# A change to a kernel

A Trainium2 kernel in Tile for eight cores. Each change is traced through the code before it is run; then its result is given, and at the end why.

## The inputs

From the reference program:

~~~python
kernel_name = 'mk_cond_resid_d2_seqx_r4_e79297'
~~~

The reference program's inputs, by name, type and shape, before any split over the cores:

~~~text
x: bfloat16 [128, 64, 256]
cond_2048: bfloat16 [128, 512]
L0_cond_W_in: bfloat16 [1024, 256]
L0_cond_W_conv: bfloat16 [512, 1, 4]
L0_cond_b_conv: bfloat16 [512]
L0_cond_ln_g: bfloat16 [512]
L0_cond_ln_b: bfloat16 [512]
L0_cond_W_xproj: bfloat16 [48, 512]
L0_cond_W_dt: bfloat16 [16, 16]
L0_cond_b_dt: bfloat16 [16]
L0_cond_A_log: bfloat16 [16]
L0_cond_D: bfloat16 [512]
L0_cond_W_out: bfloat16 [256, 512]
L1_cond_q_weight: bfloat16 [256, 256]
L1_cond_k_weight: bfloat16 [256, 256]
L1_cond_v_weight: bfloat16 [256, 256]
L1_cond_w_weight: bfloat16 [256, 256]
L1_cond_u_weight: bfloat16 [256, 256]
~~~

## The kernel

This version passes the check below. Parts that the changes do not touch are left out, as marked.

~~~python
from contextlib import ExitStack
import numpy as np
import concourse.bass as bass
from concourse import mybir
from concourse.act_funcs import IDENTITY_SAT15_5
from concourse.dve_ops import TENSOR_ADD_SAT
F32 = mybir.dt.float32
F16 = mybir.dt.float16
BF = mybir.dt.bfloat16
AF = mybir.ActivationFunctionType
ALU = mybir.AluOpType
AX = mybir.AxisListType
PSUM = bass.MemoryType.PSUM
DBG = False
B3 = ("core_a", "core_b", "hbm")
def input_shard_spec():
    return {"x": (B3, None, None), "cond_2048": (B3, None)}
def host_constants():
    eye = np.eye(128, dtype=np.float32)
    tokb = np.arange(128) % 8
    tokt = np.arange(128) // 8
    mask8 = (tokb[:, None, None] == np.arange(8)[None, :, None]).astype(np.float32)
# ... lines 23 to 52 left out
    def __init__(self, caps=None, start=None):
        self.ops, self.caps, self.start = {}, caps or {}, start or {}
    def add(self, key, eng, dur, deps, prio, fn, take=None, free=None, ready=0.0):
        self.ops[key] = (eng, dur, [d for d in deps if d is not None], prio, fn, take, free, ready)
# ... lines 57 to 62 left out
        def level(k):
            if k not in lev:
                eng, dur = self.ops[k][:2]
                lev[k] = dur + max([level(u) + lag for u in users[k]] + [self.ops[k][3]])
            return lev[k]
# ... lines 68 to 110 left out
def kernel(tc, ins, outs):
# ... lines 112 to 114 left out
    V, S, T, G, Y = nc.vector, nc.scalar, nc.tensor, nc.gpsimd, nc.sync
# ... lines 116 to 119 left out
    scr = nc.dram_tensor("wuscr", [16, 512], F16)
    scrX = nc.dram_tensor("x1scr", [16, 64, 256], F16)
    def row(name):
        return ins[name][:].rearrange("(o d) -> o d", o=1)
    es = ExitStack()
    P = es.enter_context(tc.tile_pool(name="persist", bufs=1))
    esS = ExitStack()
    PS = esS.enter_context(tc.tile_pool(name="scanp", bufs=1))
    esA = ExitStack()
    PA = esA.enter_context(tc.tile_pool(name="pha", bufs=1))
    k32 = P.tile([128, 172], F32, name="k32")
    k16 = P.tile([128, 1216], F16, name="k16")
    win = PA.tile([128, 8, 256], BF, name="win")
    wc = PA.tile([128, 4, 4], BF, name="wc")
    wv = ins["L0_cond_W_in"][:, :].rearrange("(c p) i -> p c i", p=128)
    G.dma_start(out=k16[:], in_=d16[:, :])
    Y.dma_start(out=win[:, 0:4], in_=wv[:, 0:4])
    S.dma_start(out=wc[:], in_=ins["L0_cond_W_conv"][:, :, :].rearrange("(c p) o k -> p c (o k)", p=128))
    xt = [[P.tile([128, 256], BF, name=f"xt{s}{k}") for k in range(4)] for s in range(2)]
    def load_x(eng, s, k):
        eng.dma_start(out=xt[s][k][:], in_=x[8 * s:8 * s + 8, 16 * k:16 * k + 16, :].rearrange("b t i -> t b i"))
    load_x(S, 0, 0)
    load_x(Y, 1, 0)
    temb = PA.tile([64, 512], BF, name="temb")
    S.dma_start(out=temb[:], in_=cond[:, :].unsqueeze(0).broadcast_to([4, 16, 512]))
    load_x(Y, 0, 1)
    bconv = PA.tile([128, 512], BF, name="bconv")
    G.dma_start(out=bconv[64:65, :], in_=row("L0_cond_b_conv"))
    load_x(Y, 1, 1)
    wx = PA.tile([48, 512], BF, name="wx")
    wx3 = PA.tile([16, 512], BF, name="wx3")
    wdt = PA.tile([16, 16], BF, name="wdt")
    G.dma_start(out=wx[:], in_=ins["L0_cond_W_xproj"][:, :])
    G.dma_start(out=wx3[:], in_=ins["L0_cond_W_xproj"][32:48, :])
    G.dma_start(out=wdt[:], in_=ins["L0_cond_W_dt"][:, :])
    lng = PA.tile([128, 512], BF, name="lng")
    lnb = PA.tile([128, 512], BF, name="lnb")
    Y.dma_start(out=lng[:], in_=row("L0_cond_ln_g").broadcast_to([128, 512]))
    Y.dma_start(out=lnb[:], in_=row("L0_cond_ln_b").broadcast_to([128, 512]))
    bdtA = PA.tile([128, 2, 16], BF, name="bdtA")
    G.dma_start(out=bdtA[:, 0, :], in_=row("L0_cond_b_dt").broadcast_to([128, 16]))
    G.dma_start(out=bdtA[:, 1, :], in_=row("L0_cond_A_log").broadcast_to([128, 16]))
    G.dma_start(out=k32[:], in_=d32[:, :])
# ... lines 163 to 175 left out
    Dcol = PA.tile([128, 4], BF, name="Dcol")
    G.dma_start(out=Dcol[:], in_=ins["L0_cond_D"][:].rearrange("(c p) -> p c", p=128))
    wo = PA.tile([128, 2, 512], BF, name="wo")
    wat = PA.tile([128, 5, 2, 256], BF, name="wat")
    for i, nm in enumerate(("q", "k", "v", "w", "u")):
        Y.dma_start(out=wat[:, i], in_=ins[f"L1_cond_{nm}_weight"][:, :].rearrange("(c p) i -> p c i", p=128))
    s12 = PA.tile([16, 512], BF, name="s12")
    Y.dma_start(out=s12[:], in_=cond[:, :])
    Y.dma_start(out=wo[:], in_=ins["L0_cond_W_out"][:, :].rearrange("(c p) i -> p c i", p=128))
    s1rep = P.tile([128, 2, 256], BF, name="s1rep")
    for s in range(2):
        Y.dma_start(out=s1rep[:, s, :], in_=cond[8 * s:8 * s + 8, 0:256].unsqueeze(0).broadcast_to([16, 8, 256]))
    ohrt = P.tile([128, 2, 512], F16, name="ohrt")
    V.memset(ohrt[:], 0.0)
    Y.dma_start(out=ohrt[0:16], in_=dohr[:, :].rearrange("p (r c) -> p r c", r=2))
    woT = P.tile([128, 4, 256], BF, name="woT")
    waT = P.tile([128, 5, 2, 256], BF, name="waT")
    qs = P.tile([128, 2, 16], F32, name="qs")
    vs = P.tile([128, 2, 16], F32, name="vs")
    wurep = P.tile([128, 8, 512], F16, name="wurep")
    qT = P.tile([128, 2, 2, 8, 64], F16, name="qT")
    km = P.tile([128, 2, 4, 2, 8, 64], F16, name="km")
    vsT = P.tile([128, 2, 2, 8, 64], F16, name="vsT")
    vd = P.tile([128, 16, 272], F16, name="vd")
    x1n = P.tile([128, 8, 256], F16, name="x1n")
    nhalf = P.tile([128, 2], F32, name="nhalf")
    V.memset(nhalf[:], -0.5)
    half = P.tile([128, 2], F32, name="half")
    V.memset(half[:], 0.5)
    zero16 = P.tile([128, 16], F32, name="zero16")
    V.memset(zero16[:], 0.0)
    xlT = P.tile([128, 2, 2, 8, 64], F16, name="xlT")
    mTs = [P.tile([128, 128], F16, name=f"mT{i}") for i in range(2)]
    for m in mTs:
        G.memset(m[:], 0.0)
    gT = PS.tile([128, 4, 2, 512], F16, name="gT")
    xnT = PS.tile([128, 4, 2, 512], F16, name="xnT")
    diagD = PS.tile([128, 4, 128], F16, name="diagD")
    xn = [[PS.tile([128, 512], F16, name=f"xn{s}{k}") for k in range(4)] for s in range(2)]
    Sst = [[None] * 4 for s in range(2)]
    Cb = [[PS.tile([128, 16, 8], F16, name=f"Cb{s}{k}") for k in range(4)] for s in range(2)]
    a1T = [PS.tile([128, 16], F32, name=f"a1T{k}") for k in range(4)]
    Pc = [PS.tile([128, 16], F32, name=f"Pc{k}") for k in range(4)]
    iP = [PS.tile([128, 16], F32, name=f"iP{k}") for k in range(4)]
    Lp = [PS.tile([128, 2, 16], F32, name=f"Lp{k}") for k in range(4)]
    yg = [(P if k == 3 else PS).tile([128, 4, 2, 128], F16, name=f"yg{k}") for k in range(4)]
    Irep = PS.tile([128, 128, 16], F16, name="Irep")
    bd = [PS.tile([128, 2, 16], F16, name=f"bd{k}") for k in range(4)]
    xT = PA.tile([128, 2, 2, 536], BF, name="xT")
    V.memset(xT[:, :, :, 0:24], 0.0)
    R = PA.tile([128, 512], F16, name="R")
    V.memset(R[:], 0.0)
    wcT = PA.tile([128, 2, 4, 512], BF, name="wcT")
    wgT = PA.tile([128, 2, 512], BF, name="wgT")
    wxT = PA.tile([128, 4, 48], F16, name="wxT")
    winT = PA.tile([128, 2, 512], BF, name="winT")
    cbc = PA.tile([128, 4, 512], BF, name="cbc")
    psA_es = ExitStack()
    ps = psA_es.enter_context(tc.tile_pool(name="psA", bufs=4, space=PSUM))
    wk = esA.enter_context(tc.tile_pool(name="wkA", bufs=3))
    man = es.enter_context(tc.manual_schedule(engines={mybir.EngineType.PE, mybir.EngineType.Activation, mybir.EngineType.DVE, mybir.EngineType.Pool}))
    Ibf = P.tile([128, 128], BF, name="Ibf")
    V.tensor_copy(Ibf[:], I16)
    pw = ps.tile([4, 512], BF, name="sm", bufs=1)
    for c in range(4):
        T.transpose(pw[:, c * 128:(c + 1) * 128], wc[:, c, :], Ibf[:])
    wcT4 = wk.tile([4, 512], F16, name="wcT4", bufs=1)
    V.tensor_copy(wcT4[:], pw[:])
    for lag in range(4):
        pb = ps.tile([128, 512], F32, name="xc", bufs=3)
        T.matmul(pb[:], lhsT=oh4[:, (3 - lag) * 128:(4 - lag) * 128], rhs=wcT4[:], start=True, stop=True)
        S.copy(cbc[:, lag, :], pb[:])
    pt = ps.tile([128, 2, 512], BF, name="tp", bufs=2)
# ... lines 249 to 255 left out
    def prep_xp(k, s):
        pt = pts["x", k, s] = ps.tile([128, 2, 128], BF, name="tp", bufs=2)
        for kc in range(2):
            T.transpose(pt[:, kc, :], xt[s][k][:, kc * 128:(kc + 1) * 128], Ibf[:])
    def prep_xc(k, s):
        S.copy(xT[:, :, s, 24 + 128 * k:152 + 128 * k], pts["x", k, s][:])
# ... lines 262 to 264 left out
    pc = ps.tile([64, 512], F32, name="pp", bufs=1)
# ... lines 266 to 270 left out
    def op(key, eng, dur, deps, tail=-50.0, **kw):
        def deco(f):
            add(key, eng, dur, deps, tail, f, **kw)
            return f
        return deco
# ... lines 276 to 281 left out
    def _():
        px = pts["mx"] = ps.tile([128, 4, 48], BF, name="cb", bufs=1)
        for c in range(4):
            T.transpose(px[:, c, :], wx[:, c * 128:(c + 1) * 128], Ibf[0:48, 0:48])
    @op("mxc", "DVE", 0.13, ["mx"], free="mx")
    def _():
        V.tensor_copy(wxT[:, :, 0:32], pts["mx"][:, :, 0:32])
    wdtT = wk.tile([16, 16], BF, name="wdtT", bufs=1)
    @op("md", "PE", 0.1, [], take="sm")
    def _():
        pts["md"] = ps.tile([16, 16], BF, name="sm", bufs=1)
        T.transpose(pts["md"][:], wdt[:], Ibf[0:16, 0:16])
    @op("mdc", "DVE", 0.07, ["md"], free="md")
    def _():
        V.tensor_copy(wdtT[:], pts["md"][:])
    @op("m2", "PE", 0.1, ["mdc"], take="sm")
    def _():
        pd2 = pts["m2"] = ps.tile([128, 4, 16], F32, name="sm", bufs=1)
        for c in range(4):
            T.matmul(pd2[:, c, :], lhsT=wx3[:, c * 128:(c + 1) * 128], rhs=wdtT[:], start=True, stop=True)
    @op("m2c", "DVE", 0.13, ["m2"], free="m2")
    def _():
        V.tensor_copy(wxT[:, :, 32:48], pts["m2"][:])
    @op("pg", "PE", 0.55, [], take="tp")
    def _():
        pt = pts["pg"] = ps.tile([128, 2, 512], BF, name="tp", bufs=2)
        for c in range(4):
            for kc in range(2):
                T.transpose(pt[:, kc, c * 128:(c + 1) * 128], win[:, 4 + c, kc * 128:(kc + 1) * 128], Ibf[:])
    @op("pgc", "ACT", 0.9, ["pg"], free="pg")
    def _():
        S.copy(wgT[:], pts["pg"][:])
    negA = PS.tile([128, 16], F32, name="negA")
    @op("negt", "ACT", 0.12, [])
    def _():
        S.activation(negA[:], bdtA[:, 1, :], AF.Tanh)
    @op("negs", "DVE", 0.08, ["negt"])
    def _():
        V.tensor_scalar(out=negA[:], in0=negA[:], scalar1=-0.01, scalar2=None, op0=ALU.mult)
    @op("irep", "POOL", 4.4, [])
    def _():
        G.tensor_copy(Irep[:], I16.unsqueeze(2).broadcast_to([128, 128, 16]))
    @op("diag", "DVE", 0.8, [])
    def _():
        Dc32 = wk.tile([128, 4], F32, name="Dc32", bufs=1)
        V.tensor_copy(Dc32[:], Dcol[:])
        for c in range(4):
            V.tensor_scalar(out=diagD[:, c], in0=I16, scalar1=Dc32[:, c:c + 1], scalar2=None, op0=ALU.mult)
    def conv_p(k, s):
        xc = xcs[k, s] = ps.tile([128, 512], F32, name="xc", bufs=3)
        first = True
        for lag in range(4):
            for kc in range(2):
                o = (16 * k + 3 - lag) * 8
                T.matmul(xc[:], lhsT=xT[:, kc, s, o:o + 128], rhs=wcT[:, kc, lag, :], start=first, stop=False)
                first = False
        T.matmul(xc[:], lhsT=selt[:, s, min(k, 1), :], rhs=R[:], start=False, stop=True)
    def conv_a(k, s):
        xs = xss[k, s] = wk.tile([128, 512], F16, name=f"xs{s}", bufs=3)
        S.activation(xs[:], xcs[k, s][:], AF.Silu)
    mvs = [wk.tile([128, 2, 2], F32, name=f"mv{k}", bufs=1) for k in K4]
    rss = [wk.tile([128, 2], F32, name=f"rs{k}", bufs=1) for k in K4]
    sss = [PS.tile([128, 2], F32, name=f"ss{k}") for k in K4]
    cs = {}
    def bn_s(k, s):
        st = wk.tile([128, 6], F32, name=f"st{k}{s}", bufs=1)
        V.bn_stats(st[:], xss[k, s][:])
        V.bn_aggr(mvs[k][:, s, :], st[:])
    def bn_v(k):
        V.tensor_scalar(out=rss[k][:], in0=mvs[k][:, :, 1], scalar1=1e-5, scalar2=None, op0=ALU.add)
    def bn_w(k):
        G.tensor_tensor(out=rss[k][:], in0=rss[k][:], in1=nhalf[:], op=ALU.pow)
    def nrm1(k, s):
        xh = xhs[k, s] = wk.tile([128, 512], F16, name=f"xh{s}", bufs=2)
        V.tensor_scalar(out=xh[:], in0=xss[k, s][:], scalar1=mvs[k][:, s, 0:1], scalar2=rss[k][:, s:s + 1], op0=ALU.subtract, op1=ALU.mult)
    def nrm2(k, s):
        V.tensor_tensor(out=xhs[k, s][:], in0=xhs[k, s][:], in1=lng[:], op=ALU.mult)
    def nrm3(k, s):
        V.tensor_tensor(out=xn[s][k][:], in0=xhs[k, s][:], in1=lnb[:], op=ALU.add)
    def sqr(k, s):
        junk = PS.tile([128, 512], F16, name="junk", bufs=1)
        S.activation(junk[:], xn[s][k][:], AF.Square, accum_out=sss[k][:, s:s + 1])
    def tr_p(k, s):
        ptx = pts["t", k, s] = ps.tile([128, 4, 128], F16, name="tp", bufs=2)
        for c in range(4):
            T.transpose(ptx[:, c, :], xn[s][k][:, c * 128:(c + 1) * 128], I16)
    def tr_c(k, s):
        S.copy(xnT[:, :, s, k * 128:(k + 1) * 128], pts["t", k, s][:])
    def xp_p(k):
        pp = pts["p", k] = ps.tile([128, 2, 48], F32, name="pp", bufs=1)
        for s in range(2):
            for c in range(4):
                T.matmul(pp[:, s, :], lhsT=xnT[:, c, s, k * 128:(k + 1) * 128], rhs=wxT[:, c, :], start=(c == 0), stop=(c == 3))
    for k in K4:
        cs[k] = {"a": PS.tile([128, 2, 16], F32, name=f"a{k}"), "pc": PS.tile([128, 2, 48], F32, name=f"pc{k}"),
                 "Ec": PS.tile([128, 2, 8, 16], F16, name=f"Ec{k}"), "bd32": PS.tile([128, 2, 16], F32, name=f"bd32{k}")}
    def xp_c(k):
        V.tensor_copy(cs[k]["pc"][:], pts["p", k][:])
    def xp_b(k):
        V.tensor_tensor(out=cs[k]["a"][:], in0=cs[k]["pc"][:, :, 32:48], in1=bdtA[:, 0:1, :].broadcast_to([128, 2, 16]), op=ALU.add)
    def xp_t(k):
        S.activation(cs[k]["a"][:], cs[k]["a"][:], AF.Tanh)
    def xp_e(k):
        for s in range(2):
            G.tensor_tensor(out=cs[k]["Ec"][:, s], in0=cs[k]["pc"][:, s, 16:32].unsqueeze(1).broadcast_to([128, 8, 16]), in1=m8, op=ALU.mult)
    def nm_d(k):
        nm = cs[k]["nm"] = PS.tile([128, 2], F32, name=f"nm{k}")
        V.tensor_scalar(out=nm[:], in0=sss[k][:], scalar1=1.0, scalar2=None, op0=ALU.min)
    def nm_g(k):
        nm = cs[k]["nm"]
        G.tensor_tensor(out=nm[:], in0=nm[:], in1=half[:], op=ALU.pow)
        G.tensor_tensor(out=cs[k]["bd32"][:], in0=cs[k]["pc"][:, :, 0:16], in1=nm[:].unsqueeze(2).broadcast_to([128, 2, 16]), op=ALU.mult)
    def c1_a(k):
        d = cs[k]
        a = d["a"]
        V.tensor_tensor(out=a[:], in0=a[:], in1=negA[:].unsqueeze(1).broadcast_to([128, 2, 16]), op=ALU.mult)
        V.tensor_scalar(out=a[:], in0=a[:], scalar1=1.0, scalar2=None, op0=ALU.add)
        Ea = d["Ea"] = PS.tile([128, 2, 8, 16], F32, name="Ea", bufs=2)
        for s in range(2):
            V.tensor_tensor(out=Ea[:, s], in0=m8, in1=a[:, s, :].unsqueeze(1).broadcast_to([128, 8, 16]), op=ALU.mult)
    def c1_p(k, tag="sm"):
        d = cs[k]
        pa = d["pa"] = ps.tile([128, 2, 16], F32, name=tag, bufs=1)
        for s in range(2):
            T.matmul(pa[:, s, :], lhsT=d["Ea"][:, s].rearrange("p b n -> p (b n)"), rhs=selT32, start=True, stop=True)
    def c1_b(k):
        d = cs[k]
        ra = PS.tile([128, 16], F32, name="ra", bufs=2)
        V.reciprocal(ra[:], d["a"][:, 1, :])
        V.scalar_tensor_tensor(out=bd[k][:, 1, :], in0=d["bd32"][:, 1, :], scalar=1.55, in1=ra[:], op0=ALU.mult, op1=ALU.mult)
    def c1_c(k):
        pa = cs[k]["pa"]
        V.tensor_tensor_scan(out=Pc[k][:], data0=pa[:, 0, :], data1=zero16[:], initial=(1.0 if k == 0 else Pc[k - 1][:, 15:16]),
                             op0=ALU.mult, op1=ALU.add)
        V.tensor_copy(a1T[k][:], pa[:, 1, :])
        V.reciprocal(iP[k][:], Pc[k][:])
    def c1_d(k):
        Fi = cs[k]["Fi"] = PS.tile([128, 16, 8], F32, name="Fi", bufs=2)
        V.tensor_tensor(out=Fi[:], in0=iP[k][:].unsqueeze(2).broadcast_to([128, 16, 8]), in1=mbn.unsqueeze(1).broadcast_to([128, 16, 8]), op=ALU.mult)
    def c1_q(k, tag="cb"):
        d = cs[k]
        pcb = d["pcb"] = ps.tile([128, 2, 16, 8], F16, name=tag, bufs=1)
        for s in range(2):
            T.transpose(pcb[:, s].rearrange("p t b -> p (t b)"), d["Ec"][:, s].rearrange("p b n -> p (b n)"), I16)
    def c1_e(k):
        pcb = cs[k]["pcb"]
        V.tensor_tensor(out=Cb[0][k][:], in0=pcb[:, 0], in1=Pc[k][:].unsqueeze(2).broadcast_to([128, 16, 8]), op=ALU.mult)
        V.tensor_scalar(out=Cb[1][k][:], in0=pcb[:, 1], scalar1=1.0 / 1.55, scalar2=None, op0=ALU.mult)
    def c1_l(k):
        V.tensor_scalar(out=Lp[k][:, 0, :], in0=iP[k][:], scalar1=10.0, scalar2=None, op0=ALU.mult)
        V.tensor_scalar(out=Lp[k][:, 1, :], in0=iP[k][:], scalar1=-10.0, scalar2=None, op0=ALU.mult)
    def c2_p(k, tag="sm"):
        pit = cs[k]["pit"] = ps.tile([128, 16], F32, name=tag, bufs=1)
        T.matmul(pit[:], lhsT=cs[k]["Fi"][:].rearrange("p t b -> p (t b)"), rhs=nsel, start=True, stop=True)
    def c2_d(k):
        V.tensor_tensor(out=bd[k][:, 0, :], in0=cs[k]["bd32"][:, 0, :], in1=cs[k]["pit"][:], op=ALU.mult)
    def build(k, eng, ss=(1, 0)):
        for s in ss:
            Sst[s][k] = PS.tile([128, 16, 128], F16, name=f"S{s}", bufs=4)
            sv = Sst[s][k][:].rearrange("p t (b n) -> p (t b) n", n=16)
            nch = 4 if eng is G else 1
            w = 128 // nch
            for q in range(nch):
                r = slice(q * w, (q + 1) * w)
                eng.tensor_tensor(out=sv[:, r], in0=Irep[:, r], in1=bd[k][:, s, :].unsqueeze(1).broadcast_to([128, w, 16]), op=ALU.mult)
    for s in range(2):
        Sst[s][0] = PS.tile([128, 16, 128], F16, name=f"S{s}", bufs=4)
    def build0(s, q):
        sv = Sst[s][0][:].rearrange("p t (b n) -> p (t b) n", n=16)
        r = slice(32 * q, 32 * q + 32)
        V.tensor_tensor(out=sv[:, r], in0=Irep[:, r], in1=bd[0][:, s, :].unsqueeze(1).broadcast_to([128, 32, 16]), op=ALU.mult)
    def gate_p(s, c):
        pg = pts["g", s, c] = ps.tile([128, 512], F32, name="xc", bufs=3)
        for kc in range(2):
            T.matmul(pg[:], lhsT=wgT[:, kc, c * 128:(c + 1) * 128], rhs=xT[:, kc, s, 24:536], start=(kc == 0), stop=(kc == 1))
    def gate_a(s, c):
        S.activation(gT[:, c, s, :], pts["g", s, c][:], AF.Silu)
    dc = wk.tile([128, 5, 32], F32, name="dc", bufs=1)
    wsq = wk.tile([128, 5, 512], BF, name="wsq", bufs=1)
    sT = wk.tile([128, 4, 16], F32, name="sT", bufs=1)
    sq = wk.tile([128, 4, 16], BF, name="sq", bufs=1)
    dcw = wk.tile([128, 4, 16], F16, name="dcw", bufs=1)
    wu16 = wk.tile([16, 512], F16, name="wu16", bufs=1)
    @op("ss", "PE", 0.2, [], take="pp", ready=3.0)
    def _():
        psq = pts["ss"] = ps.tile([128, 4, 16], BF, name="pp", bufs=1)
        for c in range(4):
            T.transpose(psq[:, c, :], s12[:, c * 128:(c + 1) * 128], Ibf[0:16, 0:16])
    @op("ssc", "DVE", 0.4, ["ss"], free="ss")
    def _():
        V.tensor_copy(sT[:], pts["ss"][:])
        V.tensor_tensor(out=sq[:], in0=sT[:], in1=sT[:], op=ALU.mult)
    @op("so", "PE", 0.53, [], take="tp", ready=4.0)
    def _():
        pt = pts["so"] = ps.tile([128, 4, 256], BF, name="tp", bufs=2)
        for c in range(2):
            for d in range(4):
                T.transpose(pt[:, d, c * 128:(c + 1) * 128], wo[:, c, d * 128:(d + 1) * 128], Ibf[:])
    @op("soc", "ACT", 0.9, ["so"], 8, free="so")
    def _():
        S.copy(woT[:], pts["so"][:])
    def sw_p(i):
        pt = pts["w", i] = ps.tile([128, 2, 256], BF, name="tp", bufs=2)
        for c in range(2):
            for kc in range(2):
                T.transpose(pt[:, kc, c * 128:(c + 1) * 128], wat[:, i, c, kc * 128:(kc + 1) * 128], Ibf[:])
    def sw_c(i):
        S.copy(waT[:, i], pts["w", i][:])
    def sw_q(i):
        wf = waT[:, i].rearrange("p k o -> p (k o)")
        V.tensor_tensor(out=wsq[:, i], in0=wf, in1=wf, op=ALU.mult)
# ... lines 493 to 497 left out
    def _():
        pdc = pts["sp"] = ps.tile([128, 5, 2, 16], F32, name="cb", bufs=1)
        for i in range(5):
            for oc in range(2):
                for kc in range(2):
                    T.matmul(pdc[:, i, oc, :], lhsT=wsq[:, i, kc * 256 + oc * 128:kc * 256 + oc * 128 + 128],
                             rhs=sq[:, (0 if i < 3 else 2) + kc, :], start=(kc == 0), stop=(kc == 1))
    @op("spc", "DVE", 0.23, ["sp"], free="sp")
    def _():
        V.tensor_scalar(out=dc[:], in0=pts["sp"][:].rearrange("p a b c -> p a (b c)"), scalar1=1e-8, scalar2=None, op0=ALU.add)
    @op("sz", "ACT", 2.8, ["spc"])
    def _():
        S.activation(dc[:], dc[:], AF.Sqrt)
    @op("sr", "DVE", 1.5, ["sz"])
    def _():
        V.reciprocal(dc[:], dc[:])
        V.tensor_copy(dcw[:], dc[:, 3:5, :].rearrange("p a (b c) -> p (a b) c", b=2))
        qf, vf = qs[:].rearrange("p a b -> p (a b)"), vs[:].rearrange("p a b -> p (a b)")
        V.scalar_tensor_tensor(out=qf, in0=dc[:, 0, :], scalar=0.25, in1=dc[:, 1, :], op0=ALU.mult, op1=ALU.mult)
        V.tensor_tensor(out=vf, in0=dc[:, 2, :], in1=sT[:, 2:4, :].rearrange("p a b -> p (a b)"), op=ALU.mult)
    @op("su", "PE", 0.3, ["sr"], take="cb")
    def _():
        pwu = pts["su"] = ps.tile([16, 4, 128], F16, name="cb", bufs=1)
        for j in range(4):
            T.transpose(pwu[:, j, :], dcw[:, j, :], I16)
    @op("suc", "DVE", 0.33, ["su"], 24, free="su")
    def _():
        V.tensor_copy(wu16[:], pts["su"][:].rearrange("p a b -> p (a b)"))
        Y.dma_start(out=scr[:, :], in_=wu16[:])
        sc4 = scr[:, :].rearrange("(p two) i -> two p i", two=2)
        for h in range(2):
            Y.dma_start(out=wurep[64 * h:64 * h + 64], in_=sc4[h:h + 1].broadcast_to([64, 8, 512]))
    prev = None
    for k in K4:
        c = lambda f, *a: (lambda: f(*a))
        n = lambda nm, *a: (nm, k) + a
        for s in S2:
            add(n("cp", s), "PE", 3.9 if prev is None else 2.4, ([n("xc", s)] if k else []) + ([prev] if prev else []), -50.0, c(conv_p, k, s), take="xc")
            prev = n("cp", s)
            add(n("ca", s), "ACT", 0.48, [n("cp", s)] + ([("n1", 0, s)] if k == 3 else []), -50.0, c(conv_a, k, s), free=n("cp", s))
            add(n("bs", s), "DVE", 0.8, [n("ca", s)], -50.0, c(bn_s, k, s))
        add(n("bv"), "DVE", 0.07, [n("bs", 0), n("bs", 1)], -50.0, c(bn_v, k))
        add(n("bw"), "POOL", 0.66, [n("bv")], -50.0, c(bn_w, k))
        for s in S2:
            add(n("n1", s), "DVE", 0.32, [n("bw")] + ([("n3", k - 2, s)] if k > 1 else []), -50.0, c(nrm1, k, s))
            add(n("n2", s), "DVE", 0.34, [n("n1", s)], -50.0, c(nrm2, k, s))
            add(n("n3", s), "DVE", 0.34, [n("n2", s)], -50.0, c(nrm3, k, s))
            if k < 3:
                add(n("sq", s), "ACT", 0.61, [n("n3", s)], -50.0, c(sqr, k, s))
            add(n("tp", s), "PE", 0.26, [n("n3", s)], -50.0, c(tr_p, k, s), take="tp")
            add(n("tc", s), "ACT", 0.48, [n("tp", s)], -50.0, c(tr_c, k, s), free=n("tp", s))
        add(n("pp"), "PE", 0.2, [n("tc", 0), n("tc", 1), "m2c", "mxc"], -50.0, c(xp_p, k), take="pp")
        add(n("pc"), "DVE", 0.16, [n("pp")], -50.0, c(xp_c, k), free=n("pp"))
        add(n("pb"), "DVE", 0.1, [n("pc")], -50.0, c(xp_b, k))
        add(n("pt"), "ACT", 0.12, [n("pb")], 1.3, c(xp_t, k))
        add(n("pe"), "POOL", 0.6, [n("pc")], -50.0, c(xp_e, k))
        if k < 3:
            add(n("nd"), "DVE", 0.07, [n("sq", 0), n("sq", 1)], -50.0, c(nm_d, k))
            add(n("ng"), "POOL", 0.95, [n("nd"), n("pc")], -50.0, c(nm_g, k))
        if k < 1:
            w = 0.0 if k == 0 else -4.0
            add(n("1a"), "DVE", 0.9, [n("pt"), "negs"], -50.0, c(c1_a, k))
            add(n("1p"), "PE", 0.4, [n("1a")], -50.0, c(c1_p, k), take="sm")
            add(n("1c"), "DVE", 0.45, [n("1p")] + ([("1c", 0)] if k else []), -50.0, c(c1_c, k), free=n("1p"))
            add(n("1b"), "DVE", 0.5, [n("1a"), n("ng")], w, c(c1_b, k))
            add(n("1d"), "DVE", 0.2, [n("1c")], -50.0, c(c1_d, k))
            add(n("1q"), "PE", 0.15, [n("pe")], -50.0, c(c1_q, k), take="cb")
            add(n("1e"), "DVE", 0.33, [n("1q"), n("1c")], w, c(c1_e, k), free=n("1q"))
            add(n("1l"), "DVE", 0.15, [n("1c")], w, c(c1_l, k))
            add(n("2p"), "PE", 0.06, [n("1d")], -50.0, c(c2_p, k), take="sm")
            add(n("2d"), "DVE", 0.1, [n("2p"), n("ng")], w, c(c2_d, k), free=n("2p"))
            if k == 0:
                for q in range(4):
                    add(("b1", q), "DVE", 0.34, [n("1b"), "irep"], 0.0, c(build0, 1, q))
                    add(("b0", q), "DVE", 0.34, [n("2d"), "irep"], 0.0, c(build0, 0, q))
    for s in S2:
        for g in K4:
            add(("gp", s, g), "PE", 0.53, ["pgc"] + [("xc", k, s) for k in range(1, 4)], -50.0, (lambda s=s, g=g: gate_p(s, g)), take="xc")
            add(("ga", s, g), "ACT", 0.48, [("gp", s, g)], 1.3, (lambda s=s, g=g: gate_a(s, g)), free=("gp", s, g))
    urgent = {(nm, k) + s for k in K4 for nm, s in (("tp", (0,)), ("tp", (1,)), ("pp", ()), ("1p", ()), ("1q", ()), ("2p", ()))}
    est = plan.run(critical=True, urgent=urgent)
    if DBG:
        for k in sorted(est, key=est.get):
            print("PLAN", round(est[k] - plan.ops[k][1] + 18.3, 2), round(est[k] + 18.3, 2), plan.ops[k][0], k)
    vd5 = vd[:].rearrange("p b (j l d) -> p b j l d", l=2, d=17)
    psA_es.close()
    psS_es = ExitStack()
    ps = psS_es.enter_context(tc.tile_pool(name="psS", bufs=2, space=PSUM, reuse_waits="tile"))
    esA.close()
    wkS = esS.enter_context(tc.tile_pool(name="wkS", bufs=2, reuse_waits="tile"))
    zt, vt, gs, ws, ys = {}, {}, {}, {}, {}
    pend = []
    def p_v(t):
        if t < 64:
            k, tt = divmod(t, 16)
            v0 = vt[t] = ps.tile([128, 512], F32, name="v0", bufs=2)
            T.matmul(v0[:], lhsT=Sst[0][k][:, tt, :], rhs=xn[0][k][:], start=True, stop=True)
    def p_z(t, hf):
        if t < 64:
            k, tt = divmod(t, 16)
            z = zt[t, hf] = ps.tile([128, 256], F32, name="z", bufs=3)
            T.matmul(z[:], lhsT=Sst[1][k][:, tt, :], rhs=xn[1][k][:, hf * 256:(hf + 1) * 256], start=True, stop=(t == 0))
    def p_w(t, hf):
        k, tt = divmod(t, 16)
        z = zt.pop((t, hf))
        if t:
            T.matmul(z[:], lhsT=I16, rhs=ws[t - 1, hf][:], start=False, stop=True)
        w = ws[t, hf] = wkS.tile([128, 256], F16, name=f"w{hf}", bufs=5)
        S.activation(w[:], z[:], IDENTITY_SAT15_5, scale=a1T[k][:, tt:tt + 1])
    def p_g(t):
        k, tt = divmod(t, 16)
        v0 = vt.pop(t)
        g = gs[t] = wkS.tile([128, 512], F16, name="g", bufs=5)
        l1, l0 = Lp[k][:, 0, tt:tt + 1], Lp[k][:, 1, tt:tt + 1]
        if t == 0:
            V.tensor_scalar(out=g[:], in0=v0[:], scalar1=l1, scalar2=l0, op0=ALU.min, op1=ALU.max)
        else:
            V.custom_op(TENSOR_ADD_SAT, out=g[:], in0=gs[t - 1][:], in1=v0[:], s0=l1, s1=l0)
    def p_y(t):
        k, tt = divmod(t, 16)
        if tt % 8 == 0:
            y = ys[0] = ps.tile([128, 4, 2, 64], F32, name="y", bufs=2)
            for c in range(4):
                T.matmul(y[:, c], lhsT=diagD[:, c, :], rhs=xnT[:, c, :, k * 128 + tt * 8:k * 128 + tt * 8 + 64],
                         start=(c == 0), stop=False, skip_group_check=True)
        y = ys[0]
        q8 = (tt % 8) * 8
        for s in range(2):
            for c in range(4):
                src = gs[t][:, c * 128:(c + 1) * 128] if s == 0 else ws[t, c // 2][:, (c % 2) * 128:(c % 2) * 128 + 128]
                T.matmul(y[:, c, s, q8:q8 + 8], lhsT=src, rhs=Cb[s][k][:, tt, :],
                         start=False, stop=(tt % 8 == 7), skip_group_check=True)
        if tt % 8 == 7:
            pend.extend([(k, tt, y, 0), (k, tt, y, 1)])
    def p_yg():
        if pend:
            k, tt, y, s = pend.pop(0)
            o = (tt - 7) * 8
            V.tensor_tensor(out=yg[k][:, :, s, o:o + 64], in0=y[:, :, s], in1=gT[:, :, s, k * 128 + o:k * 128 + o + 64], op=ALU.mult)
    wvl = [waT[:, 2, kc, :].rearrange("p (j l d) -> p j l d", l=2, d=16) for kc in range(2)]
    class Pre:
        def __init__(self, k, pool):
            self.k, self.tw = k, slice(16 * k, 16 * k + 16)
            self.wk = pool
            self.mv = self.wk.tile([128, 2, 2], F32, name="mv")
            self.rs = self.wk.tile([128, 2], F32, name="rs")
            self.px, self.x1, self.xm, self.xl, self.pt, self.pq = {}, {}, {}, {}, {}, {}
            self.bank = ("wk", 1)
        def scratch(self, shape, dt):
            return ps.tile(shape, dt, name=self.bank[0], bufs=self.bank[1])
        def wout(self, s, cs=(0, 1, 2, 3)):
            if 0 in cs:
                self.px[s] = self.scratch([128, 256], F32)
            for c in cs:
                T.matmul(self.px[s][:], lhsT=yg[self.k][:, c, s, :], rhs=woT[:, c, :], start=(c == 0), stop=(c == 3))
        def x1f(self, s):
            x1 = self.x1[s] = self.wk.tile([128, 256], F16, name="x1", bufs=3)
            V.tensor_tensor(out=x1[:], in0=self.px[s][:], in1=xt[s][self.k][:], op=ALU.add)
            Y.dma_start(out=scrX[8 * s:8 * s + 8, self.tw, :].rearrange("b t i -> t b i"), in_=x1[:])
        def xmf(self, s):
            xm = self.xm[s] = self.wk.tile([128, 256], F16, name="xm", bufs=3)
            V.tensor_tensor(out=xm[:], in0=self.x1[s][:], in1=s1rep[:, s, :], op=ALU.mult)
        def st1(self, s):
            st = self.px[s] = self.wk.tile([128, 6], F32, name="st")
            V.bn_stats(st[:], self.xm[s][:])
        def st2(self, s):
            V.bn_aggr(self.mv[:, s, :], self.px[s][:])
        def st3(self, s0, s1):
            self.st3_d(s0, s1)
            self.st3_g(s0, s1)
        def st3_d(self, s0, s1):
            V.tensor_scalar(out=self.rs[:, s0:s1], in0=self.mv[:, s0:s1, 1], scalar1=1e-5, scalar2=None, op0=ALU.add)
        def st3_g(self, s0, s1):
            r = self.rs[:, s0:s1]
            G.tensor_tensor(out=r, in0=r, in1=nhalf[:, s0:s1], op=ALU.pow)
        def norm(self, s):
            xl = self.xl[s] = self.wk.tile([128, 256], F16, name="xl")
            V.tensor_scalar(out=xl[:], in0=self.xm[s][:], scalar1=self.mv[:, s, 0:1], scalar2=self.rs[:, s:s + 1], op0=ALU.subtract, op1=ALU.mult)
        def trans(self, s):
            pt = self.pt[s] = self.scratch([128, 2, 128], F16)
            for kc in range(2):
                T.transpose(pt[:, kc, :], self.xl[s][:, kc * 128:(kc + 1) * 128], I16)
        def copyT(self, s, eng=None, kcs=(0, 1)):
            for kc in kcs:
                o, i = xlT[:, kc, s, :, self.tw].rearrange("p b t -> p t b"), self.pt[s][:, kc, :].rearrange("p (t b) -> p t b", b=8)
                (S.copy if eng is None else eng.tensor_copy)(o, i)
        def proj(self, i, s):
            pq = self.scratch([128, 2, 128], F32)
            for oc in range(2):
                for kc in range(2):
                    T.matmul(pq[:, oc, :], lhsT=waT[:, i, kc, oc * 128:oc * 128 + 128], rhs=xlT[:, kc, s, :, self.tw], start=(kc == 0), stop=(kc == 1))
            self.pq[i, s] = pq[:].rearrange("p o (b t) -> p o b t", t=16)
        def dst(self, buf, s):
            return buf[:, :, s, :, self.tw]
        def scaled(self, buf, i, v, s):
            V.tensor_tensor(out=self.dst(buf, s), in0=self.pq[i, s], in1=v[:, :, 8 * s:8 * s + 8].unsqueeze(3).broadcast_to([128, 2, 8, 16]), op=ALU.mult)
        def keys(self, s):
            kk = self.wk.tile([128, 2, 8, 16], F16, name="kk", bufs=2)
            S.copy(kk[:], self.pq[1, s])
            for pr in range(4):
                G.tensor_scalar(out=km[:, :, pr, s, :, self.tw], in0=kk[:], scalar1=parmask[:, pr:pr + 1], scalar2=None, op0=ALU.mult)
        def kcopy(self, s):
            pk = self.pq[1, s]
            kk = self.pq[1, s] = self.wk.tile([128, 2, 8, 16], F16, name="kk", bufs=2)
            S.copy(kk[:], pk)
        def kmask(self, s):
            for pr in range(4):
                V.tensor_scalar(out=km[:, :, pr, s, :, self.tw], in0=self.pq[1, s][:], scalar1=parmask[:, pr:pr + 1], scalar2=None, op0=ALU.mult)
        def keys_d(self, s):
            self.kcopy(s)
            self.kmask(s)
        def background(self):
            a, b = 0, 1
            return {
                2: (lambda: self.wout(a, (0, 1)), None, None),
                3: (lambda: self.wout(a, (2, 3)), None, None),
                4: (lambda: self.wout(b, (0, 1)), lambda: self.x1f(a), None),
                5: (lambda: self.wout(b, (2, 3)), lambda: self.xmf(a), None),
                6: (None, lambda: self.x1f(b), None),
                7: (None, lambda: self.st1(a), None),
                8: (None, lambda: (self.st2(a), self.xmf(b)), None),
                9: (None, lambda: (self.st3(0, 1), self.st1(b)), None),
                10: (lambda: self.trans(a), lambda: (self.st2(b), self.norm(a)), None),
                11: (lambda: self.proj(1, a), lambda: self.st3(1, 2), lambda: self.copyT(a)),
                12: (lambda: self.trans(b), lambda: self.norm(b), lambda: self.keys(a)),
                13: (lambda: self.proj(1, b), None, lambda: self.copyT(b)),
                14: (lambda: self.proj(0, a), None, lambda: (self.keys_d if self.k == 2 else self.keys)(b)),
                15: (lambda: self.proj(0, b), lambda: self.scaled(qT, 0, qs, a), None),
                16: (None if self.k == 2 else lambda: self.proj(2, a), lambda: self.scaled(qT, 0, qs, b), None),
                17: (lambda: self.proj(2, b), lambda: self.scaled(vsT, 2, vs, a), None),
                18: (None, lambda: self.scaled(vsT, 2, vs, b), None),
            }
    G.memset(vd[:], 0.0)
    for l in range(2):
        G.memset(vd5[64 * l:64 * l + 64, :, :, l, 16:17], 1.0)
    def run(f):
        if f is not None:
            f()
    c1s = {}
    L = lambda f, *a: (lambda: f(*a))
    seq = lambda *fs: (lambda: [f() for f in fs])
    wk_ = "wk"
    c1s[1] = (L(c1_p, 1, wk_), L(c1_a, 1), L(sqr, 3, 0))
    c1s[2] = (L(c1_q, 1, wk_), seq(L(c1_c, 1), L(c1_b, 1), L(c1_d, 1)), L(sqr, 3, 1))
    c1s[3] = (L(c2_p, 1, wk_), L(c1_e, 1), None)
    c1s[4] = (None, seq(L(c2_d, 1), L(nm_d, 3), L(nm_g, 3), L(build, 1, G)), None)
    c1s[5] = (L(c1_p, 2, wk_), L(c1_a, 2), None)
    c1s[6] = (None, seq(L(c1_c, 2), L(c1_l, 1)), None)
    c1s[7] = (L(c1_q, 2, wk_), L(c1_b, 2), None)
    c1s[8] = (None, L(c1_d, 2), None)
    c1s[9] = (L(c2_p, 2, wk_), L(c1_e, 2), None)
    c1s[10] = (None, seq(L(c2_d, 2), L(c1_l, 2), L(build, 2, G)), None)
    c1s[11] = (L(c1_p, 3, wk_), L(c1_a, 3), None)
    c1s[12] = (None, L(c1_c, 3), None)
    c1s[13] = (L(c1_q, 3, wk_), L(c1_b, 3), None)
    c1s[14] = (None, L(c1_d, 3), None)
    c1s[15] = (L(c2_p, 3, wk_), L(c1_e, 3), None)
    c1s[16] = (None, seq(L(c2_d, 3), L(c1_l, 3), L(build, 3, G)), None)
    p_v(0)
    p_z(0, 0)
    p_z(0, 1)
    sched = {}
    for t, f in c1s.items():
        sched.setdefault(t, []).append(f)
    def step_bg(t, i):
        for f in sched.get(t, ()):
            run(f[i])
    for t in range(64):
        k, tt = divmod(t, 16)
        if tt == 0 and k:
            pre2 = Pre(k - 1, wkS)
            for o, f in pre2.background().items():
                sched.setdefault(t + o, []).append(f)
        p_w(t, 0)
        p_v(t + 1)
        step_bg(t, 2)
        p_w(t, 1)
        p_z(t + 1, 0)
        step_bg(t, 1)
        p_yg()
        p_g(t)
        if t:
            p_y(t - 1)
        p_z(t + 1, 1)
        step_bg(t, 0)
    p_y(63)
    dum = wkS.tile([128, 1], F32, name="dum", bufs=1)
    S.activation(dum[:], ws[63, 1][:, 0:1], AF.Exp)
    step_bg(64, 1)
    p_yg()
    p_yg()
    psS_es.close()
    esS.close()
    PO = es.enter_context(tc.tile_pool(name="outp", bufs=1, reuse_waits="tile"))
    obuf = [PO.tile([128, 256], BF, name=f"obuf{p}") for p in range(8)]
    every = [PO.tile([128, 8, 256], BF, name=f"every{p}") for p in range(8)]
    cc = es.enter_context(tc.collective(replica_groups=[list(range(8))], shared_outs=[e[:] for e in every], sems=8))
    ps = es.enter_context(tc.tile_pool(name="psB", bufs=1, space=PSUM, reuse_waits="tile"))
    wb = es.enter_context(tc.tile_pool(name="wkB", bufs=2, reuse_waits="tile"))
    pre = Pre(3, wb)
    pvs = {}
    def values_p(s, g, bank):
        pre.bank = bank
        pv = pvs[s, g] = pre.scratch([128, 4, 8, 16], F32)
        for b in range(4):
            for l in range(2):
                for kc in range(2):
                    T.matmul(pv[64 * l:64 * l + 64, b], lhsT=xlT[:, kc, s, 4 * g + b, :], rhs=wvl[kc][:, :, l, :],
                             start=(kc == 0), stop=(kc == 1), skip_group_check=True, tile_position=(0, 64 * l))
    def values_c(s, g, l):
        o = 8 * s + 4 * g
        r = slice(64 * l, 64 * l + 64)
        S.copy(vd5[r, o:o + 4, :, l, 0:16], pvs[s, g][r])
    ov = out[:, :, :].rearrange("b t i -> (b t) i").rearrange("(r p q) c -> p q r c", r=8, p=8)
    pes, ons, scs, pms, pts, pots, pos, fos, pfs, rcs = {}, {}, {}, {}, {}, {}, {}, {}, {}, {}
    def guard(f):
        return lambda p: f(p) if 0 <= p <= 7 else None
    @guard
    def a_s(p):
        s, bb = p // 4, 2 * (p % 4)
        sc = scs[p] = ps.tile([128, 2, 512], F32, name="sc", bufs=2)
        scv = sc[:].rearrange("p r (o h k) -> p r o h k", o=2, h=4)
        for oc in range(2):
            for b2 in range(2):
                for r in range(2):
                    T.matmul(scv[64 * b2:64 * b2 + 64, r, oc], lhsT=qT[64 * r:64 * r + 64, oc, s, bb + b2, :],
                             rhs=km[64 * r:64 * r + 64, oc, :, s, bb + b2, :], start=(oc == 0), stop=False,
                             skip_group_check=True, tile_position=(64 * r, 64 * b2))
    @guard
    def a_max(p):
        mx = pms[p] = wb.tile([128, 16], F16, name="mx")
        V.reduce_max(mx[:].rearrange("p (r c) -> p r c", r=2), scs[p][:].rearrange("p r (c k) -> p r c k", k=64), axis=AX.X)
    @guard
    def a_pm(p):
        mx = pms[p]
        pm = pms[p] = ps.tile([16, 128], F16, name="pf")
        T.transpose(pm[:], mx[:], I16)
    @guard
    def a_mt(p):
        S.mul(mTs[p % 2][0:16, :], pms[p][:], -1.0)
    @guard
    def a_sub(p):
        for r in range(2):
            T.matmul(scs[p][:, r, :], lhsT=mTs[p % 2][:], rhs=ohrt[:, r, :], start=False, stop=True, skip_group_check=True)
    @guard
    def a_exp(p):
        pe = pes[p] = wb.tile([128, 2, 2, 2, 128], F16, name="pe")
        S.activation(pe[:].rearrange("p r o h c -> p r (o h c)"), scs[p][:], AF.Exp)
    @guard
    def a_pt(p):
        pe = pes[p]
        ppt = ps.tile([128, 8, 128], F16, name="tp")
        for oc in range(2):
            for r in range(2):
                for h in range(2):
                    T.transpose(ppt[:, oc * 4 + r * 2 + h, :], pe[:, r, oc, h, :], I16)
        pts[p] = ppt
    @guard
    def a_ptc(p):
        pT = wb.tile([128, 8, 128], F16, name="pT")
        S.copy(pT[:], pts[p][:])
        pts[p] = pT
    @guard
    def a_av(p):
        pT = pts[p]
        po = pos[p] = ps.tile([128, 8, 2, 17], F32, name="po")
        for j in range(8):
            for b2 in range(2):
                T.matmul(po[64 * b2:64 * b2 + 64, j], lhsT=pT[:, j, 64 * b2:64 * b2 + 64], rhs=vd[:, 2 * p + b2, j * 34:j * 34 + 34],
                         start=True, stop=True, skip_group_check=True, tile_position=(0, 64 * b2))
    @guard
    def a_rc(p):
        rc = rcs[p] = wb.tile([128, 8, 2], F32, name="rc")
        V.reciprocal(rc[:], pos[p][:, :, :, 16])
    @guard
    def a_on(p):
        on = ons[p] = wb.tile([128, 8, 2, 16], F16, name="on")
        V.tensor_tensor(out=on[:], in0=pos[p][:, :, :, 0:16], in1=rcs[p][:].unsqueeze(3).broadcast_to([128, 8, 2, 16]), op=ALU.mult)
    @guard
    def a_pot(p):
        pot = pots[p] = ps.tile([128, 2, 128], F16, name="po")
        onf = ons[p][:].rearrange("p j l d -> p (j l d)")
        for oc in range(2):
            T.transpose(pot[:, oc, :], onf[:, oc * 128:(oc + 1) * 128], I16)
    @guard
    def a_ot(p):
        pot = pots[p]
        oT = pots[p] = wb.tile([128, 2, 128], F16, name="oT")
        V.tensor_tensor(out=oT[:].rearrange("p o (b t) -> p o b t", b=2), in0=pot[:].rearrange("p o (b t) -> p o b t", b=2),
                        in1=vs[:, :, 2 * p:2 * p + 2].unsqueeze(3).broadcast_to([128, 2, 2, 64]), op=ALU.mult)
    def a_sk(p):
        s, bb = p // 4, 2 * (p % 4)
        sk = fos["k", p] = ps.tile([128, 256], F32, name="mm")
        for oc in range(2):
            T.matmul(sk[:], lhsT=vsT[:, oc, s, bb:bb + 2, :].rearrange("p b t -> p (b t)"), rhs=waT[:, 4, oc, :], start=(oc == 0), stop=(oc == 1))
    def a_skd(p):
        f2 = fos["f", p] = wb.tile([128, 256], F16, name="f2")
        V.tensor_tensor(out=f2[:], in0=fos["k", p][:], in1=wurep[:, p, 256:512], op=ALU.mult)
    def a_ska(p):
        G.tensor_tensor(out=x1n[:, p, :], in0=x1n[:, p, :], in1=fos["f", p][:], op=ALU.add)
    @guard
    def a_pf(p):
        oT = pots[p]
        pf = pfs[p] = ps.tile([128, 256], F32, name="pf")
        for oc in range(2):
            T.matmul(pf[:], lhsT=oT[:, oc, :], rhs=waT[:, 3, oc, :], start=(oc == 0), stop=(oc == 1))
    @guard
    def a_fo(p):
        fo = fos[p] = wb.tile([128, 256], F16, name="fo")
        V.tensor_tensor(out=fo[:], in0=pfs[p][:], in1=wurep[:, p, 0:256], op=ALU.mult)
    @guard
    def a_ob(p):
        V.tensor_tensor(out=obuf[p][:], in0=fos[p][:], in1=x1n[:, p, :], op=ALU.add)
        send(p)
    def send(p):
        inc = cc.remote_dma_broadcast_einops(every[p][:], obuf[p][:], remote_sem=cc.sems[p], repeat="R p f -> S p R f")
        cc.wait_inc(cc.sems[p], inc, acquire=[every[p][:]])
        Y.dma_start(out=ov[p], in_=every[p][:])
    plan = Plan()
    add = plan.add
    def bank(tag, f, *a, who=pre):
        def g():
            who.bank = (tag, 1)
            f(*a)
        return g
    def val(s, g, prio):
        plan.add(("v", s, g), "PE", 0.8, [("ct", s)], prio, lambda: values_p(s, g, ("mm", 1)), take="mm")
        plan.add(("vc", s, g, 0), "ACT", 0.48, [("v", s, g)], prio, lambda: values_c(s, g, 0))
        plan.add(("vc", s, g, 1), "ACT", 0.48, [("v", s, g), ("vc", s, g, 0)], prio, lambda: values_c(s, g, 1), free=("v", s, g))
    due = dict(s=0, max=0.5, pm=1.8, mt=2, sub=2.3, exp=3.1, pt=4.2, ptc=5, av=6.1, rc=6.5, on=6.9, pot=7.3, ot=7.7, pf=8.2, fo=8.8, ob=9.3, sk=4, skd=4.5, ska=5)
    def load_x1(s):
        pre.x1f(s)
        for p in range(4 * s, 4 * s + 4):
            Y.dma_start(out=x1n[:, p, :], in_=scrX[2 * p:2 * p + 2, :, :].rearrange("b t c -> (b t) c"))
    def pre3(s):
        o = 9.0 * s
        n = lambda nm: (nm, s)
        c = lambda f, *a: (lambda: f(*a))
        add(n("wo"), "PE", 0.6, [], o - 8, bank("mm" if s else "po", pre.wout, s), take="mm" if s else "po", ready=0.3 + 0.3 * s)
        add(n("x1"), "DVE", 0.34, [n("wo")], o - 7.2, c(load_x1, s), free=n("wo"))
        add(n("xm"), "DVE", 0.2, [n("x1")], o - 6.8, c(pre.xmf, s))
        add(n("st"), "DVE", 0.34, [n("xm")], o - 6.6, c(pre.st1, s))
        add(n("ag"), "DVE", 0.08, [n("st")], o - 6.2, c(pre.st2, s))
        add(n("rs"), "DVE", 0.07, [n("ag")], o - 6.1, c(pre.st3_d, s, s + 1))
        add(n("rw"), "POOL", 0.35, [n("rs")], o - 6, c(pre.st3_g, s, s + 1))
        add(n("nr"), "DVE", 0.26, [n("rw")], o - 5.5, c(pre.norm, s))
        add(n("tr"), "PE", 0.25, [n("nr")], o - 5, bank("tp", pre.trans, s), take="tp")
        add(n("ct"), "ACT", 0.4, [n("tr")], o - 4.5, c(pre.copyT, s), free=n("tr"))
        add(n("pk"), "PE", 0.45, [n("ct")], o - 3.6, bank("mm", pre.proj, 1, s), take="mm")
        add(n("kc"), "ACT", 0.28, [n("pk")], o - 3, c(pre.kcopy, s), free=n("pk"))
        add(n("pq"), "PE", 0.45, [n("ct")], o - 3.2, bank("po", pre.proj, 0, s), take="po")
        add(n("dq"), "DVE", 0.34, [n("pq")], o - 2.6, c(pre.scaled, qT, 0, qs, s), free=n("pq"))
        add(n("km"), "DVE", 0.8, [n("kc")], o - 2, c(pre.kmask, s))
        add(n("pv"), "PE", 0.45, [n("ct")], 5 + o, bank("mm", pre.proj, 2, s), take="mm")
        add(n("dv"), "DVE", 0.34, [n("pv")], 5.5 + o, c(pre.scaled, vsT, 2, vs, s), free=n("pv"))
        add(n("pv2"), "PE", 0.45, [], 4 + o, bank("mm", pre2.proj, 2, s, who=pre2), take="mm")
        add(n("dv2"), "DVE", 0.34, [n("pv2")], 4.5 + o, c(pre2.scaled, vsT, 2, vs, s), free=n("pv2"))
        val(s, 0, 3 + 1.2 * o)
# ... lines 956 to 959 left out
        def d(n, q=p):
            return (n, q) if q >= 0 else None
        def add(n, eng, dur, f, deps, **kw):
            plan.add((n, p), eng, dur, deps, 3.05 * p + due[n], lambda: f(p), **kw)
# ... lines 964 to 987 left out
~~~

## The check

Each version is built for the chip and then run in the instruction-level simulator with its race detector on. The run must end, and the outputs must be finite and agree with the reference within bounds. A version can fail by a data race, a semaphore race, a deadlock, NaN or inf, wrong values, a read of memory that it has not written, or a refusal by the build. The simulator fills memory that was never written with NaN and refuses most reads of bytes that still belong to an earlier tile. Tile gives a tile its slot at its first write; tiles of one tag take their slots in the order in which the code first writes them, while other ready work may be reordered; a deadlock over slots is found when the kernel is built.

## Change 1, to the kernel above

~~~diff
--- before.py
+++ after.py
@@ -718,9 +718,9 @@
                 8: (None, lambda: (self.st2(a), self.xmf(b)), None),
                 9: (None, lambda: (self.st3(0, 1), self.st1(b)), None),
                 10: (lambda: self.trans(a), lambda: (self.st2(b), self.norm(a)), None),
-                11: (lambda: self.proj(1, a), lambda: self.st3(1, 2), lambda: self.copyT(a)),
-                12: (lambda: self.trans(b), lambda: self.norm(b), lambda: self.keys(a)),
-                13: (lambda: self.proj(1, b), None, lambda: self.copyT(b)),
+                11: (None, lambda: self.st3(1, 2), lambda: self.copyT(a)),
+                12: (lambda: (self.proj(1, a), self.trans(b)), lambda: self.norm(b), None),
+                13: (lambda: self.proj(1, b), None, lambda: (self.keys(a), self.copyT(b))),
                 14: (lambda: self.proj(0, a), None, lambda: (self.keys_d if self.k == 2 else self.keys)(b)),
                 15: (lambda: self.proj(0, b), lambda: self.scaled(qT, 0, qs, a), None),
                 16: (None if self.k == 2 else lambda: self.proj(2, a), lambda: self.scaled(qT, 0, qs, b), None),
@@ -752,7 +752,8 @@
     c1s[13] = (L(c1_q, 3, wk_), L(c1_b, 3), None)
     c1s[14] = (None, L(c1_d, 3), None)
     c1s[15] = (L(c2_p, 3, wk_), L(c1_e, 3), None)
-    c1s[16] = (None, seq(L(c2_d, 3), L(c1_l, 3), L(build, 3, G)), None)
+    c1s[16] = (None, seq(L(c2_d, 3), L(c1_l, 3)), None)
+    c1s[30] = (None, L(build, 3, G), None)
     p_v(0)
     p_z(0, 0)
     p_z(0, 1)
~~~

### Trace

1. The diff, hunk by hunk.
   - `background()`, entry 11: `self.proj(1, a)` leaves position 0, while `st3(1, 2)` and `copyT(a)` stay.
   - Entry 12: position 0 becomes `(self.proj(1, a), self.trans(b))`, and position 2 loses `keys(a)`.
   - Entry 13: position 2 becomes `(self.keys(a), self.copyT(b))`, and `proj(1, b)` stays at position 0. PSUM tag "wk", `xlT`, `kk` and `km` are touched.
   - `c1s[16]` loses `build(3, G)`, which becomes `c1s[30]`. `Sst[*][3]`, tags S0/S1 (`bufs=4`), `bd[3]`, `Irep` and the Pool queue are touched.

2. Order inside one trip of the scan loop: `p_w(t, 0)`, `p_v(t + 1)`, `step_bg(t, 2)`, `p_w(t, 1)`, `p_z(t + 1, 0)`, `step_bg(t, 1)`, `p_yg`, `p_g`, `p_y(t - 1)`, `p_z(t + 1, 1)`, `step_bg(t, 0)`. Position 2 thus runs early in the trip and position 0 last. `tc.manual_schedule(engines={PE, Activation, DVE, Pool})` covers the four compute engines, so their queues are taken to follow the order written.

3. PSUM banks of `psS`: v0 2, z 3, y 2, wk 1 make 8, all of them. `self.bank = ("wk", 1)` gives every `scratch` tile the same single slot. No ninth bank is available, and the sum is unchanged.

4. How did the old order use that slot? For k = 0 the base trip is 16. Trip 26: `trans(a)`. Trip 27: `copyT(a)` reads it, then `proj(1, a)` writes the next wk tile. Trip 28: `keys(a)` does `S.copy(kk[:], self.pq[1, s])`, then `trans(b)`. Trip 29: `copyT(b)`, then `proj(1, b)`. Each tile had its ACT reader written before the next tile's first write.

5. The new order for k = 0. Trip 27: `copyT(a)` reads trans(a)'s tile. Trip 28, position 0: `proj(1, a)` takes the wk slot, and `trans(b)` on PE immediately wants that slot. Trip 29, position 2: `keys(a)` performs the only read of proj(1, a)'s tile, then `copyT(b)`. Question: can `trans(b)` get its slot before trip 29's ACT work?

6. It cannot: the slot is freed only after the read by `S.copy(kk[:], self.pq[1, s])`, and that instruction is on ACT in trip 29. What stands before it in the ACT queue? In `p_w(29, 0)`: `S.activation(w[:], z[:], IDENTITY_SAT15_5, ...)`. That activation reads z after `T.matmul(z[:], lhsT=I16, rhs=ws[t - 1, hf][:], start=False, stop=True)` for t = 29, hf = 0. The matmul stands on PE behind `trans(b)` of trip 28.

7. The chain closes. PE: `trans(b)` waits for the ACT copy. ACT: the copy is queued behind the activation of w(29, 0). That activation waits for the PE matmul of trip 29, queued behind `trans(b)`. The Trainium skill's PSUM page states that ScalarE's queue is strict FIFO and that MATMULs start and complete in program order; only LDWEIGHTS is pulled ahead. Neither side can step past the other.

8. Does any line give a second slot or an earlier read? `scratch` passes `bufs=self.bank[1]`, which is 1, and `pre2 = Pre(k - 1, wkS)` keeps that value until the loop is over. `reuse_waits="tile"` names how reuse waits, and adds no slot. Nothing else reads `pq[1, a]` before `keys`. The same pattern recurs at trips 44/45 (k = 1) and 60/61 (k = 2).

9. Other places: `build(3, G)` at trip 30. S0/S1 have four slots for k = 0..3, so no slot is reused. `bd[3]` is complete after `c1_b(3)` at trip 13 and `c2_d(3)` at trip 16. The first readers are `p_v(48)` and `p_z(48, ...)`, called in trip 47, so `Sst[s][3]` is set by then. This closes clean.

10. Does the later `build` collide with wk users? The other c1s entries end at trip 16, and `build` takes no PSUM. `proj(1, a)` reads `xlT` written by `copyT(a)` at trip 27, before trip 28. `trans(b)` still follows `norm(b)` in trip 28. No stale read or missing name appears.

11. Weighing: the lines of `begin` are not printed, but they do not bear on the scan. The certain fault is the circular wait over the lone wk slot, first met at trips 28/29. It would be escaped if ACT's copy could be moved ahead of the trip's activation, which manual scheduling of ACT should exclude. The forecast is a deadlock, found when slots are assigned at build.

Verdict before the run: it deadlocks (chance of passing: 4 in 100).

### Result

The version deadlocked.

~~~text
concourse.bass_interp.DeadlockException: Deadlock detected!
Tile wk_1654 (needed by I-1655, InstMatmult from kernel.py::679) is waiting for a slot of tag 'wk' (without tag= or offset=, a tile's tag is its name) of pool 'psS' (bufs=1); all of that tag's slots are held by wk_1649.
If the tiles on a line above must be live at the same time, raise bufs= for their tag or give some of them another tag.
Core 0, ins I-1656, InstMatmult from kernel.py::679 deadlocked waiting for instruction I-1655, InstMatmult from kernel.py::679 to start in instruction I-1656
Core 0, ins I-1657, InstMatmult from kernel.py::604 deadlocked waiting for instruction I-1656, InstMatmult from kernel.py::679 to start in instruction I-1657
Core 0, ins I-1659, InstActivation from kernel.py::606 deadlocked waiting for instruction I-1657, InstMatmult from kernel.py::604 to complete in instruction I-1659
Core 0, ins I-1661, InstMatmult from kernel.py::594 deadlocked waiting for instruction I-1657, InstMatmult from kernel.py::604 to start in instruction I-1661
Core 0, ins I-1663, InstTensorCopy from kernel.py::696 deadlocked waiting for instruction I-1659, InstActivation from kernel.py::606 to start in instruction I-1663
Core 0, ins I-1664, InstTensorScalarPtr from kernel.py::698 deadlocked waiting for instruction I-1663, InstTensorCopy from kernel.py::696 to complete in instruction I-1664
Core 0, ins I-1665, InstTensorScalarPtr from kernel.py::698 deadlocked waiting for instruction I-1663, InstTensorCopy from kernel.py::696 to complete in instruction I-1665
Core 0, ins I-1665, InstTensorScalarPtr from kernel.py::698 deadlocked waiting for instruction I-1664, InstTensorScalarPtr from kernel.py::698 to start in instruction I-1665
Core 0, ins I-1666, InstTensorScalarPtr from kernel.py::69
~~~

## Trying a fix

Steps 5 to 7 found it: wk_1654 is `trans(b)`'s tile (I-1655), wk_1649 that of `proj(1, a)`, I-1663 the `S.copy` in `keys`, queued behind activation I-1659, which needs matmul I-1657. The repair must issue that copy before `trans(b)`, while keeping the delayed projection and build.

~~~diff
--- before.py
+++ after.py
@@ -720,6 +720,6 @@
                 10: (lambda: self.trans(a), lambda: (self.st2(b), self.norm(a)), None),
                 11: (None, lambda: self.st3(1, 2), lambda: self.copyT(a)),
-                12: (lambda: (self.proj(1, a), self.trans(b)), lambda: self.norm(b), None),
-                13: (lambda: self.proj(1, b), None, lambda: (self.keys(a), self.copyT(b))),
+                12: (lambda: (self.proj(1, a), self.keys(a), self.trans(b)), lambda: self.norm(b), None),
+                13: (lambda: self.proj(1, b), None, lambda: self.copyT(b)),
                 14: (lambda: self.proj(0, a), None, lambda: (self.keys_d if self.k == 2 else self.keys)(b)),
                 15: (lambda: self.proj(0, b), lambda: self.scaled(qT, 0, qs, a), None),
~~~

The copy in `keys(a)` now depends only on `proj(1, a)` and stands on ACT ahead of the next trip's activations, so it frees the single wk slot for `trans(b)`. The bank sum stays 8 and `kk` keeps two slots. Pool masks still precede `build(3, G)`, whose S0/S1 tiles use the fourth slots. The remaining risk is a second fault from the late build on the Pool queue, which looks small. Chance of passing: 93 in 100.

The patched version passed the check.

The run confirms that reading the projection's tile before `trans(b)` cures the fault; it was not run on a chip. `keys(a)` no longer waits for trip 29, and `trans(b)` waits for its copy within trip 28. Two statements are too wide: "depends only on `proj(1, a)`" omits earlier masks, whose `kk` slots (`bufs=2`) later blocks reuse; "Pool masks still precede `build(3, G)`" holds for k = 0, not 1 or 2.

## Why change 1 failed

The rule comes from the code and the message: with one slot, the next tile's first write waits for the earlier tile's last reader, and `manual_schedule` keeps the listed engines in written order. That reader must therefore not stand in its queue behind work that needs what is queued after that write. Before the change, `keys(a)` at position 2 of entry 12 came ahead of `trans(b)` at position 0.

On a chip. The build stops while the instructions are being ordered, so no program exists and nothing reaches a chip.

The trace in hindsight. Steps 6 and 7 hold and decide the case. The assumption of steps 2 and 11, that `manual_schedule` keeps written order, is borne out by the reported start-order waits. Step 8's single slot is confirmed by `bufs=1` in the message.

Step 11's escape, the copy moved ahead of the activation, is closed to the scheduler but open to the code: the patched version writes the copy ahead of `trans(b)`. The recurrence at trips 44/45 and 60/61 follows from the code; the failing build showed one ring only.

Step 9's closing of `build(3, G)` is supported by the patched version, which keeps it at trip 30.

To carry over. When a change moves writers or readers of a tag's tiles under a fixed engine order, list the tag's tiles in written order. With `bufs=1`, each tile takes the slot of the tile one place earlier. Where a reader of that earlier tile is written after the first write of the later one, check that neither it nor anything ahead of it in its queue stands behind that write on the same engine or needs work that does.
